# A change to a kernel

A Trainium2 kernel in raw Bass. Each change is traced through the code before it is run; then its result is given, and at the end why.

## The inputs

The reference program's inputs, by name, type and shape:

~~~text
x: float32 [32, 256, 256]
ctx_512: float32 [32, 77, 128]
L0_attn_W_theta: float32 [64, 256]
L0_attn_W_phi: float32 [64, 256]
L0_attn_W_g: float32 [256, 256]
L0_xattn_Wq: float32 [256, 1024]
L0_xattn_Wk: float32 [128, 1024]
L0_xattn_Wv: float32 [128, 1024]
L0_xattn_Wo: float32 [1024, 256]
L0_xattn_bo: float32 [256]
L0_ffn_router_indices: int32 [512, 2]
L0_ffn_routing_weights: float32 [512, 8]
L0_ffn_gate_up_proj: float32 [8, 256, 512]
L0_ffn_gate_up_proj_bias: float32 [8, 512]
L0_ffn_down_proj: float32 [8, 256, 256]
L0_ffn_down_proj_bias: float32 [8, 256]
L1_attn_Wq: float32 [256, 256]
L1_attn_Wk: float32 [256, 256]
L1_attn_Wv: float32 [256, 256]
L1_attn_Wg: float32 [256, 256]
L1_attn_Wgt: float32 [256, 16]
L1_attn_Wo: float32 [256, 256]
L1_xattn_Wq: float32 [256, 256]
L1_xattn_bq: float32 [256]
L1_xattn_Wk: float32 [128, 256]
L1_xattn_bk: float32 [256]
L1_xattn_Wv: float32 [128, 256]
L1_xattn_bv: float32 [256]
L1_ffn_gate_weight: float32 [8, 256]
L1_ffn_ln_gamma: float32 [256]
L1_ffn_ln_beta: float32 [256]
L1_ffn_wi: float32 [8, 256, 1024]
L1_ffn_wo: float32 [8, 1024, 256]
L1_ffn_conf_w1: float32 [128, 256]
L1_ffn_conf_b1: float32 [128]
L1_ffn_conf_w2: float32 [1, 128]
L1_ffn_conf_b2: float32 [1]
L1_ffn_comp_w: float32 [1, 256]
L1_ffn_comp_b: float32 [1]
~~~

## The kernel

This version passes the check below. Parts that the changes do not touch are left out, as marked.

~~~python
from contextlib import ExitStack
import concourse.bass as bass
from concourse import mybir
ALU = mybir.AluOpType
ACT = mybir.ActivationFunctionType
AX = mybir.AxisListType
F32 = mybir.dt.float32
BF16 = mybir.dt.bfloat16
I32 = mybir.dt.int32
P = 128
B, T, D = 32, 256, 256
NT = T // P
# ... lines 13 to 146 left out
def cross_attention(nc, res, ident, half, eps, ctxT, ctx_loaded, wq_d, wk_d, wv_d, wo_d, bo_d):
# ... lines 148 to 154 left out
    with ExitStack() as ctx:
# ... lines 156 to 202 left out
        def _(pool):
# ... lines 204 to 213 left out
            def stage_context(b):
                pool.wait_ge(v_done, b * 2)
                nc.gpsimd.tensor_copy(ctx_cur[:], ctxT[:, b]).then_inc(ctx_ready, 1)
            pool.wait_ge(w_loaded, 80)
            pool.wait_ge(ctx_loaded, 16)
            with pool.Fori(0, B) as b:
                stage_context(b)
# ... lines 221 to 417 left out
        def _(dve):
            def norm_stats(b):
                for t in range(NT):
                    last = nc.vector.bn_stats(st[:, t], res[:, b, t])
                last.then_inc(stats, 1)
                dve.wait_ge(stats, b + 1)
                dve.sem_inc(stats_seen)
                for t in range(NT):
                    last = nc.vector.bn_aggr(mv[:, t], st[:, t])
                last.then_inc(aggr, 1)
# ... lines 428 to 455 left out
            def body(b, more):
# ... lines 457 to 459 left out
                if more:
                    norm_stats(nb)
# ... lines 462 to 478 left out
            norm_stats(0)
# ... lines 480 to 487 left out
def expert_ffn(nc, res, ident, half, eps, idx_d, rw_d, wgu_d, bgu_d, wdn_d, bdn_d):
# ... lines 489 to 491 left out
    with ExitStack() as ctx:
# ... lines 493 to 569 left out
        def _(pe):
# ... lines 571 to 584 left out
            def hidden(e, u, first=False):
                for m in range(2 * KD):
                    if not first:
# ... lines 588 to 591 left out
            def down(e, u, first=False):
                pe.wait_ge(inter_ready, e + 1)
                for t in range(TI):
                    if t % 2 == 0 and not first:
# ... lines 596 to 601 left out
            hidden(0, 0, first=True)
# ... lines 603 to 606 left out
            down(0, 0, first=True)
# ... lines 608 to 693 left out
def gated_retention(nc, res, ident, half, eps, x_w, const):
    H, HD, U = RET_H, RET_D, RET_U
    HT = H // 2
    with ExitStack() as ctx:
# ... lines 698 to 706 left out
        after = sb("after", [P, P])
# ... lines 708 to 781 left out
        def steps(engine, body):
            body(0, prev=False, nxt=True, nxt2=True)
            with engine.Fori(1, B - 2) as b:
                body(b, prev=True, nxt=True, nxt2=True)
            body(B - 2, prev=True, nxt=True, nxt2=False)
            body(B - 1, prev=True, nxt=False, nxt2=False)
# ... lines 788 to 796 left out
        def _(pool):
# ... lines 798 to 844 left out
            def body(b, prev, nxt, nxt2):
# ... lines 846 to 848 left out
                if nxt2:
                    norm_scale(b + 2, True)
                causal(b, 1)
                if nxt2:
# ... lines 853 to 872 left out
        def _(pe):
# ... lines 874 to 958 left out
            def body(b, prev, nxt, nxt2):
# ... lines 960 to 1041 left out
        def _(act):
# ... lines 1043 to 1091 left out
            def body(b, prev, nxt, nxt2):
# ... lines 1093 to 1144 left out
        def _(dve):
            def norm_stats(b):
                for t in range(NT):
                    last = nc.vector.bn_stats(st[:, t], res[:, b, t])
                last.then_inc(stats, 1)
                dve.wait_ge(stats, b + 1)
                dve.sem_inc(seen)
                for t in range(NT):
                    last = nc.vector.bn_aggr(mv[:, t], st[:, t])
                last.then_inc(aggr, 1)
# ... lines 1155 to 1229 left out
            def body(b, prev, nxt, nxt2):
# ... lines 1231 to 1234 left out
                if nxt2:
                    norm_stats(b + 2)
# ... lines 1237 to 1248 left out
                if nxt2:
# ... lines 1250 to 1262 left out
            for b in range(2):
                norm_stats(b)
# ... lines 1265 to 1276 left out
def cross_attention_and_tokens(nc, res, ident, ctxT, wqT_d, bq_d, wk_d, bk_d, wv_d, bv_d, logits, gammaT, betaT, gateT, x5_d, out):
# ... lines 1278 to 1281 left out
    with ExitStack() as ctx:
# ... lines 1283 to 1309 left out
        ctx_cur = sb("ctx_cur", [P, S])
        kT = sb("kT", [P, KD, S])
        kq = sb("kq", [P, KD, S])
        v = sb("v", [S, D])
        nmx = sb("nmx", [P, NT])
        prob = sb("prob", [P, NT, S])
        rsum = sb("rsum", [P, NT])
        rinv = sb("rinv", [P, NT])
        pT = sb("pT", [S, NT, P])
        n5 = sb("n5", [P, NT, D])
        tokT = sb("tokT", [P, KD, T])
        fin = sb("fin", [P, B, NT, D])
        ps_x = psum("ps_x", [P, KD, T])
        ps_k = psum("ps_k", [P, 512])
        ps_kq = psum("ps_kq", [P, 512])
        ps_v = psum("ps_v", [P, 512])
        ps_s = psum("ps_s", [P, 512])
        ps_p = psum("ps_p", [P, 512])
        ps_o = psum("ps_o", [P, NT, D])
        ps_n = psum("ps_n", [P, KD, T])
        k_out, kq_out, s_out = (x[:, 0:2 * S].rearrange("p (k s) -> p k s", k=2) for x in (ps_k, ps_kq, ps_s))
        l_out = ps_k[:, 256:256 + NT * E].rearrange("p (t e) -> p t e", t=NT)
        w_loaded, set_ready, bias_ready, stats, seen, aggr, var_eps, rstd_ready, xn_ready, resid_ready, ctx_ready = map(
            sem, "w_loaded set_ready bias_ready stats seen aggr var_eps rstd_ready xn_ready resid_ready ctx_ready".split())
        xT_done, k_done, kq_done, v_done, s_done, pT_done, o_done, nT_done, l_done = map(
            sem, "xT_done k_done kq_done v_done s_done pT_done o_done nT_done l_done".split())
        xT_ready, k_ready, kq_ready, v_ready, max_ready, exp_ready, pT_ready, inv_ready, res_ready = map(
            sem, "xT_ready k_ready kq_ready v_ready max_ready exp_ready pT_ready inv_ready res_ready".split())
        scale_step, scale_ready, n5_ready, x5_ready, tok_ready, l_ready, x5_out, fin_out = map(
            sem, "scale_step scale_ready n5_ready x5_ready tok_ready l_ready x5_out fin_out".split())
        block = ctx.enter_context(nc.Block())
        def steps(engine, body):
            def parts(b):
                return dict(att=b < B, nxt=b + 1 < B, nxt2=b + 2 < B, sums=1 <= b <= B, x5=2 <= b <= B + 1, tok=b >= 3)
            for b in range(3):
                body(b, **parts(b))
            with engine.Fori(3, B - 2) as b:
                body(b, att=True, nxt=True, nxt2=True, sums=True, x5=True, tok=True)
            for b in range(B - 2, B + 3):
                body(b, **parts(b))
        @block.sync
        def _(sp):
            with nc.allow_non_contiguous_dma("biases, one element a partition"):
                sp.dma_start(bq[:], bq_d.rearrange("(k p) -> p k", p=P)).then_inc(w_loaded, 16)
                sp.dma_start(bk[:], bk_d.rearrange("(k p) -> p k", p=P)).then_inc(w_loaded, 16)
            sp.dma_start(wqT[:], wqT_d.rearrange("(k p) n -> p k n", p=P)).then_inc(w_loaded, 16)
            sp.dma_start(wk[:], wk_d).then_inc(w_loaded, 16)
            sp.dma_start(wv[:], wv_d).then_inc(w_loaded, 16)
            sp.dma_start(bv[:], bv_d.rearrange("(a n) -> a n", a=1).partition_broadcast(S)).then_inc(w_loaded, 16)
            for g in range(B // GROUP):
                group = slice(g * GROUP, (g + 1) * GROUP)
                sp.wait_ge(x5_ready, (g + 1) * GROUP)
                sp.dma_start(x5_d.rearrange("(b t p) d -> p b t d", p=P, t=NT)[:, group], res[:, group]).then_inc(x5_out, 16)
                sp.dma_start(out.rearrange("b (t p) d -> p b t d", p=P)[:, group], fin[:, group]).then_inc(fin_out, 16)
            for s in (x5_out, fin_out):
                sp.wait_ge(s, B // GROUP * 16)
        LOADED = 96
        @block.gpsimd
        def _(pool):
            def stage_context(b):
                pool.wait_ge(v_done, b)
                nc.gpsimd.tensor_copy(ctx_cur[:], ctxT[:, b]).then_inc(ctx_ready, 1)
            def norm_scale(n, lo, hi):
                pool.wait_ge(aggr, n + 1)
                nc.gpsimd.tensor_tensor(veps[:, lo:hi], mv[:, lo:hi, :, 1], eps[:, lo:hi], ALU.add).then_inc(var_eps, 1)
                pool.wait_ge(var_eps, n + 1)
                nc.gpsimd.tensor_tensor(rstd[:, lo:hi], veps[:, lo:hi], half[:, lo:hi], ALU.pow).then_inc(rstd_ready, 1)
            def x5_scales(b, n):
                pool.wait_ge(rstd_ready, n + 1)
                nc.gpsimd.tensor_tensor(r2[:], rstd[:, 1], rstd[:, 1], ALU.mult).then_inc(scale_step, 1)
                pool.wait_ge(scale_step, b * 4 + 1)
                nc.gpsimd.tensor_tensor(v5[:], r2[:], mv[:, 1, :, 1], ALU.mult).then_inc(scale_step, 1)
                pool.wait_ge(scale_step, b * 4 + 2)
                nc.gpsimd.tensor_tensor(v5eps[:], v5[:].unsqueeze(1).to_broadcast([P, 2, NT]), eps_n[:], ALU.add).then_inc(scale_step, 1)
                pool.wait_ge(scale_step, b * 4 + 3)
                nc.gpsimd.tensor_tensor(rn[:], v5eps[:], half[:], ALU.pow).then_inc(scale_step, 1)
                pool.wait_ge(scale_step, b * 4 + 4)
                nc.gpsimd.tensor_tensor(scale_n[:], rn[:], rstd[:, 1].unsqueeze(1).to_broadcast([P, 2, NT]), ALU.mult)\
                    .then_inc(scale_ready, 1)
            def keep_residual(b):
# ... lines 1390 to 1399 stand in the diff
                    keep_residual(b + 2)
            nc.gpsimd.memset(half[:], -0.5)
            nc.gpsimd.memset(eps[:], EPS)
            nc.gpsimd.memset(eps_n[:, 0], EPS)
            nc.gpsimd.memset(eps_n[:, 1], EPS / 4).then_inc(set_ready, 1)
            pool.wait_ge(set_ready, 1)
            stage_context(0)
            for b in range(2):
                norm_scale(b, 0, 1)
                keep_residual(b)
            stage_context(1)
            steps(pool, body)
        @block.tensor
        def _(pe):
            def transpose_x(b):
                pe.wait_ge(xn_ready, b + 1)
                for k in range(KD):
                    for t in range(NT):
                        last = nc.tensor.transpose(ps_x[:, k, t * P:(t + 1) * P], xn[:, t, k * P:(k + 1) * P], ident[:])
                last.then_inc(xT_done, 1)
            def project_k(b):
                pe.wait_ge(ctx_ready, b + 1)
                for m in range(KD):
                    last = nc.tensor.matmul(k_out[:, m], wk[:, m * P:(m + 1) * P], ctx_cur[:], start=True, stop=True)
                last.then_inc(k_done, 1)
            def fold_q(b):
                pe.wait_ge(k_ready, b + 1)
                for m in range(KD):
                    for k in range(KD):
                        last = nc.tensor.matmul(kq_out[:, m], wqT[:, k, m * P:(m + 1) * P], kT[:, k], start=k == 0, stop=k == KD - 1)
                last.then_inc(kq_done, 1)
            def project_v(b):
                nc.tensor.matmul(ps_v[0:S, 0:D], ctx_cur[:], wv[:], start=True, stop=True).then_inc(v_done, 1)
            def scores(b):
                pe.wait_ge(xT_ready, b + 1)
                pe.wait_ge(kq_ready, b + 1)
                for t in range(NT):
                    for k in range(KD):
                        nc.tensor.matmul(s_out[:, t], xT[:, k, t * P:(t + 1) * P], kq[:, k], start=k == 0, stop=False)
                    for k in range(KD):
                        last = nc.tensor.matmul(s_out[:, t], bq_rows[:, k], kT[:, k], start=False, stop=k == KD - 1)
                last.then_inc(s_done, 1)
            def transpose_probs(b):
                pe.wait_ge(exp_ready, b * NT + NT)
                for t in range(NT):
                    last = nc.tensor.transpose(ps_p[0:S, t * P:(t + 1) * P], prob[:, t], ident[:])
                last.then_inc(pT_done, 1)
            def values(b):
                pe.wait_ge(pT_ready, b + 1)
                pe.wait_ge(v_ready, b + 1)
                pe.wait_ge(res_ready, b * NT)
                for t in range(NT):
                    last = nc.tensor.matmul(ps_o[:, t], pT[:, t], v[:], start=True, stop=True)
                last.then_inc(o_done, 1)
            def transpose_n5(b):
                pe.wait_ge(n5_ready, b + 1)
                for k in range(KD):
                    for t in range(NT):
                        last = nc.tensor.transpose(ps_n[:, k, t * P:(t + 1) * P], n5[:, t, k * P:(k + 1) * P], ident[:])
                last.then_inc(nT_done, 1)
            def route_logits(b):
                pe.wait_ge(tok_ready, b + 1)
                for t in range(NT):
                    for k in range(KD):
                        last = nc.tensor.matmul(l_out[:, t], tokT[:, k, t * P:(t + 1) * P], gateT[:, k], start=k == 0, stop=k == KD - 1)
                last.then_inc(l_done, 1)
            def body(b, att, nxt, nxt2, sums, x5, tok):
                if att:
                    scores(b)
                if tok:
                    pe.wait_ge(l_ready, b - 3)
                if nxt:
                    project_k(b + 1)
                if tok:
                    transpose_n5(b - 3)
                if nxt:
                    transpose_x(b + 1)
                if att:
                    transpose_probs(b)
                if nxt:
                    fold_q(b + 1)
                if tok:
                    route_logits(b - 3)
                if att:
                    values(b)
                if nxt:
                    project_v(b + 1)
            pe.wait_ge(w_loaded, LOADED)
            pe.wait_ge(bias_ready, 1)
            transpose_x(0)
            project_k(0)
            fold_q(0)
            project_v(0)
            steps(pe, body)
        @block.scalar
        def _(act):
            def copy_x(b):
                act.wait_ge(xT_done, b + 1)
                nc.scalar.activation(xT[:], ps_x[:], ACT.Copy).then_inc(xT_ready, 1)
            def copy_k(b):
                act.wait_ge(k_done, b + 1)
                for m in range(KD):
                    last = nc.scalar.activation(kT[:, m], k_out[:, m], ACT.Identity, bias=bk[:, m:m + 1])
                last.then_inc(k_ready, 1)
            def copy_kq(b):
                act.wait_ge(kq_done, b + 1)
                nc.scalar.activation(kq[:], kq_out, ACT.Copy).then_inc(kq_ready, 1)
            def exponential(b):
                act.wait_ge(max_ready, b + 1)
                for t in range(NT):
                    nc.scalar.activation(prob[:, t], s_out[:, t], ACT.Exp, bias=nmx[:, t:t + 1],
                                         accum_out=rsum[:, t:t + 1]).then_inc(exp_ready, 1)
            def copy_pT(b):
                act.wait_ge(pT_done, b + 1)
                nc.scalar.activation(pT[:].rearrange("s t i -> s (t i)"), ps_p[0:S, 0:NT * P], ACT.Copy).then_inc(pT_ready, 1)
            def tokens(b):
                act.wait_ge(nT_done, b + 1)
                for k in range(KD):
                    last = nc.scalar.activation(tokT[:, k], ps_n[:, k], ACT.Identity, scale=gammaT[:, k:k + 1], bias=betaT[:, k:k + 1])
                last.then_inc(tok_ready, 1)
            def body(b, att, nxt, nxt2, sums, x5, tok):
                if att:
                    exponential(b)
                if nxt:
                    copy_k(b + 1)
                if tok:
                    tokens(b - 3)
                if att:
                    copy_pT(b)
                if nxt:
                    copy_x(b + 1)
                    copy_kq(b + 1)
            act.wait_ge(w_loaded, LOADED)
            copy_x(0)
            copy_k(0)
            copy_kq(0)
# ... lines 1536 to 1547 stand in the diff
                    if b is not None:
                        for t in range(NT):
                            last = nc.vector.bn_aggr(mv[:, i, t], st[:, i, t])
                last.then_inc(aggr, 1)
            def norm_apply(b):
                dve.wait_ge(rstd_ready, b + 1)
                dve.wait_ge(xT_done, b)
                dve.wait_ge(resid_ready, b)
                for t in range(NT):
                    last = nc.vector.tensor_scalar(xn[:, t], res[:, b, t], mv[:, 0, t, 0:1], rstd[:, 0, t:t + 1],
                                                   ALU.subtract, ALU.mult)
                last.then_inc(xn_ready, 1)
            def maxima(b):
                dve.wait_ge(s_done, b + 1)
                nc.vector.tensor_reduce(nmx[:], s_out, AX.X, ALU.max, negate=True).then_inc(max_ready, 1)
            def copy_v(b):
                dve.wait_ge(v_done, b + 1)
                nc.vector.tensor_tensor(v[:], ps_v[0:S, 0:D], bv[:], ALU.add).then_inc(v_ready, 1)
            def invert_sums(b):
                dve.wait_ge(exp_ready, b * NT + NT)
                nc.vector.reciprocal(rinv[:], rsum[:]).then_inc(inv_ready, 1)
            def add_out(b):
                dve.wait_ge(inv_ready, b + 1)
                dve.wait_ge(resid_ready, b + 1)
                dve.wait_ge(o_done, b + 1)
                for t in range(NT):
                    nc.vector.scalar_tensor_tensor(res[:, b, t], ps_o[:, t], rinv[:, t:t + 1], res[:, b, t],
                                                   ALU.mult, ALU.add).then_inc(res_ready, 1)
            def x5_apply(b):
                def scaled(dst, factor):
                    for t in range(NT):
                        last = nc.vector.tensor_scalar(dst[t], res[:, b, t], mv[:, 1, t, 0:1], factor[:, t:t + 1],
                                                       ALU.subtract, ALU.mult)
                    return last
                dve.wait_ge(scale_ready, b + 1)
                scaled([fin[:, b, t] for t in range(NT)], scale_n[:, 1])
                dve.wait_ge(nT_done, b)
                scaled([n5[:, t] for t in range(NT)], scale_n[:, 0]).then_inc(n5_ready, 1)
                scaled([res[:, b, t] for t in range(NT)], rstd[:, 1]).then_inc(x5_ready, 1)
            def copy_logits(b):
                dve.wait_ge(l_done, b + 1)
                nc.vector.tensor_copy(logits[:, bass.ds(b * NT, NT)], l_out).then_inc(l_ready, 1)
# ... lines 1590 to 1601 stand in the diff
                    copy_logits(b - 3)
                if att:
                    add_out(b)
                if nxt:
                    copy_v(b + 1)
                if nxt2:
                    norm_apply(b + 2)
# ... lines 1609 to 1615 stand in the diff
def route(nc, ones, logits, before, table_d, capacity):
    NTILE, E = logits.shape[1], logits.shape[2]
    NONE = 1 << 20
    with ExitStack() as ctx:
        def sb(name, shape, dt=F32):
            return ctx.enter_context(nc.sbuf_tensor("G_" + name, shape, dt))
        def sem(name):
            return ctx.enter_context(nc.semaphore("G_" + name))
        none = sb("none", [P, E * capacity // P, 2], I32)
        no_i = sb("no_i", [P, E], I32)
        no = sb("no", [P, E])
        no8 = sb("no8", [P, E])
        top = sb("top", [P, NTILE])
        is_top = sb("is_top", [P, NTILE, E])
        cand = sb("cand", [P, NTILE, E])
        first = sb("first", [P, NTILE])
        onehot = sb("onehot", [P, NTILE, E])
        shifted = sb("shifted", [P, NTILE, E])
        expo = sb("expo", [P, NTILE, E])
        esum = sb("esum", [P, NTILE])
        prob = sb("prob", [P, NTILE])
        run = [sb(f"run{i}", [P, NTILE, E]) for i in range(2)]
        tot = sb("tot", [P, NTILE, E])
        offset = sb("offset", [P, NTILE, E])
        ahead = sb("ahead", [P, NTILE, E])
        rank = sb("rank", [P, NTILE])
        over = sb("over", [P, NTILE])
        slot = sb("slot", [P, NTILE])
        slot_i = sb("slot_i", [P, NTILE], I32)
        entry = sb("entry", [P, NTILE, 2], I32)
        ps_in = ctx.enter_context(nc.psum_tensor("G_ps_in", [P, NTILE, E], F32))
        ps_tot = ctx.enter_context(nc.psum_tensor("G_ps_tot", [P, NTILE, E], F32))
        consts, none_out, chain, shifted_ready, expo_ready, onehot_ready, counted, entry_ready, scattered = map(
            sem, "consts none_out chain shifted_ready expo_ready onehot_ready counted entry_ready scattered".split())
        block = ctx.enter_context(nc.Block())
        @block.gpsimd
        def _(pool):
            nc.gpsimd.iota(none[:], [[0, E * capacity // P], [0, 2]], base=NONE, channel_multiplier=0).then_inc(consts, 1)
            nc.gpsimd.iota(no_i[:], [[1, E]], base=0, channel_multiplier=0).then_inc(consts, 1)
            nc.gpsimd.iota(entry[:, :, 0], [[P, NTILE]], base=0, channel_multiplier=1).then_inc(consts, 1)
            pool.wait_ge(none_out, 16)
            pool.wait_ge(entry_ready, 1)
            for i in range(NTILE):
                nc.gpsimd.indirect_dma_start(out=table_d, out_offset=bass.IndirectOffsetOnAxis(ap=slot_i[:, i:i + 1], axis=0),
                                             in_=entry[:, i], in_offset=None, bounds_check=E * capacity - 1,
                                             oob_is_err=False).then_inc(scattered, 16)
            pool.wait_ge(scattered, 16 * NTILE)
        @block.sync
        def _(sp):
            sp.wait_ge(consts, 3)
            sp.dma_start(table_d.rearrange("(s p) k -> p s k", p=P), none[:]).then_inc(none_out, 16)
            sp.wait_ge(none_out, 16)
        @block.tensor
        def _(pe):
            pe.wait_ge(onehot_ready, 1)
            nc.tensor.matmul(ps_in[:], before[:], onehot[:], start=True, stop=True)
            nc.tensor.matmul(ps_tot[:], ones[:], onehot[:], start=True, stop=True).then_inc(counted, 1)
        @block.scalar
        def _(act):
            act.wait_ge(shifted_ready, 1)
            nc.scalar.activation(expo[:], shifted[:], ACT.Exp).then_inc(expo_ready, 1)
        @block.vector
        def _(dve):
            count = [0]
            def then(ins):
                count[0] += 1
                ins.then_inc(chain, 1)
                dve.wait_ge(chain, count[0])
            def per_tile(x):
                return x[:].unsqueeze(2).to_broadcast([P, NTILE, E])
            def per_expert(x):
                return x[:].unsqueeze(1).to_broadcast([P, NTILE, E])
            dve.wait_ge(consts, 3)
            then(nc.vector.tensor_copy(no[:], no_i[:]))
            nc.vector.tensor_scalar(no8[:], no[:], float(E), None, ALU.add)
            then(nc.vector.tensor_reduce(top[:], logits[:], AX.X, ALU.max))
            nc.vector.tensor_tensor(shifted[:], logits[:], per_tile(top), ALU.subtract).then_inc(shifted_ready, 1)
            then(nc.vector.tensor_tensor(is_top[:], logits[:], per_tile(top), ALU.is_ge))
            then(nc.vector.scalar_tensor_tensor(cand[:], is_top[:], -float(E), per_expert(no8), ALU.mult, ALU.add))
            then(nc.vector.tensor_reduce(first[:], cand[:], AX.X, ALU.min))
            nc.vector.tensor_tensor(onehot[:], per_expert(no), per_tile(first), ALU.is_equal).then_inc(onehot_ready, 1)
# ... lines 1697 to 1713 left out
            then(nc.vector.scalar_tensor_tensor(slot[:], first[:], float(capacity), rank[:], ALU.mult, ALU.add))
            nc.vector.tensor_tensor(slot_i[:], slot[:], over[:], ALU.add).then_inc(entry_ready, 1)
def moe_ffn(nc, ident, half, gammaT, betaT, table_d, x5_d, wi_d, wo_d, out, capacity):
    E, _, I = wi_d.shape
# ... lines 1718 to 1721 left out
    with ExitStack() as ctx:
# ... lines 1723 to 1818 left out
        def _(pe):
# ... lines 1820 to 1825 left out
            def hidden(e, u, m, first):
                if not (first and m < 2):
# ... lines 1828 to 1831 left out
            def down(e, u, first, tiles):
                for t in tiles:
                    if t % 2 == 0 and not first:
# ... lines 1835 to 1843 left out
            def body(e, u, j, first=False, more=True):
                pe.wait_ge(w_in[u], j * 32 + 32)
                pe.wait_ge(tok_ready, e + 1)
                for m in range(MI):
                    hidden(e, u, m, first)
                down(e, u, first, range(TI // 2))
                if more:
                    transpose(e + 1)
                down(e, u, first, range(TI // 2, TI))
            transpose(0)
            body(0, 0, 0, first=True)
# ... lines 1855 to 1878 left out
        def _(dve):
# ... lines 1880 to 1896 left out
            def after(e, u, n, first):
# ... lines 1898 to 1902 left out
                if not first:
# ... lines 1904 to 1960 left out
            before = ctx.enter_context(nc.sbuf_tensor("before", [P, P], F32))
# ... lines 1962 to 2028 left out
~~~

## The check

Each version is built for the chip and then run in the instruction-level simulator with its race detector on. The run must end, and the outputs must be finite and agree with the reference within bounds. A version can fail by a data race, a semaphore race, a deadlock, NaN or inf, wrong values, a read of memory that it has not written, or a refusal by the build. The simulator fills memory that was never written with NaN and refuses most reads of bytes that still belong to an earlier tile.

## Change 1, to the kernel above

~~~diff
--- before.py
+++ after.py
@@ -1390,10 +1390,10 @@
                 pool.wait_ge(xn_ready, b + 1)
                 nc.gpsimd.tensor_copy(res[:, b], xn[:]).then_inc(resid_ready, 1)
             def body(b, att, nxt, nxt2, sums, x5, tok):
+                if nxt2:
+                    stage_context(b + 2)
                 if nxt2 or sums:
                     norm_scale(b + 2, 0 if nxt2 else 1, 2 if sums else 1)
-                if nxt2:
-                    stage_context(b + 2)
                 if sums:
                     x5_scales(b - 1, b + 2)
                 if nxt2:
@@ -1536,12 +1536,13 @@
             steps(act, body)
         @block.vector
         def _(dve):
-            def norm_stats(n, first, last_of):
+            def norm_stats(first, last_of):
                 for i, b in enumerate((first, last_of)):
                     if b is not None:
                         for t in range(NT):
                             last = nc.vector.bn_stats(st[:, i, t], res[:, b, t])
                 last.then_inc(stats, 1)
+            def norm_aggregate(n, first, last_of):
                 dve.wait_ge(stats, n + 1)
                 dve.sem_inc(seen)
                 for i, b in enumerate((first, last_of)):
@@ -1590,12 +1591,16 @@
             def body(b, att, nxt, nxt2, sums, x5, tok):
                 if att:
                     maxima(b)
-                if x5:
-                    x5_apply(b - 2)
+                batches = (b + 2 if nxt2 else None, b - 1 if sums else None)
                 if sums:
                     dve.wait_ge(res_ready, b * NT)
                 if nxt2 or sums:
-                    norm_stats(b + 2, b + 2 if nxt2 else None, b - 1 if sums else None)
+                    norm_stats(*batches)
+                if x5:
+                    x5_apply(b - 2)
+                    dve.wait_ge(x5_ready, b - 1)
+                if nxt2 or sums:
+                    norm_aggregate(b + 2, *batches)
                 if att:
                     invert_sums(b)
                 if tok:
@@ -1609,7 +1614,8 @@
             dve.wait_ge(w_loaded, LOADED)
             nc.vector.tensor_copy(bq_rows[:], bq[:].unsqueeze(2).to_broadcast([P, KD, P])).then_inc(bias_ready, 1)
             for b in range(2):
-                norm_stats(b, b, None)
+                norm_stats(b, None)
+                norm_aggregate(b, b, None)
                 norm_apply(b)
             copy_v(0)
             steps(dve, body)
~~~

### Trace

1. Hunks in order.
   - Pool `body`: `stage_context(b + 2)` (waits `v_done`, writes `ctx_cur`, increments `ctx_ready`) goes ahead of `norm_scale` (`veps`, `rstd`, `aggr`, `var_eps`, `rstd_ready`).
   - Vector helpers: `norm_stats` keeps the `bn_stats` writes of `st` and the `stats` increment. `norm_aggregate` takes the `stats` wait, `seen`, the `bn_aggr` writes of `mv` and `aggr`.
   - Vector `body`: the `res_ready` wait and `norm_stats` go ahead of `x5_apply(b - 2)`, a wait on `x5_ready` is added, then `norm_aggregate`.
   - Vector prologue: two calls replace one.

2. Can the earlier `stage_context` overwrite `ctx_cur` too soon? In body b it waits `v_done` >= b+2, which `project_v(b + 1)` gives. `project_k(b + 1)` precedes that matmul on the tensor queue, and matmuls complete in program order. Both readers are finished; the wait is the guard itself, not the old position.

3. Does that position close a cycle?
   - At b=0 Pool needs `v_done` = 2, from tensor body 0. That body needs `xn_ready` 2 and `ctx_ready` 2 (both from prologues), and `exp_ready` 2, which follows from `maxima(0)` at the head of Vector body 0.
   - For b=10, `v_done` must reach 12. Tensor body 10 needs `xn_ready` 12, `v_ready` 11, `res_ready` 20, `n5_ready` 8 and `l_ready` 7, all from Vector bodies up to 9, plus `maxima(10)`. None needs Pool body 10.
   - Vector's `norm_apply(12)` waits for Pool's `rstd_ready` 13, but `copy_v(11)` ahead of it already waits for `v_done` 12. No cycle appears.
   - At b=29 the staged batch is 31, after which `nxt2` is false.

4. Can Vector body b stall at its new order? `res_ready` >= 2b comes from `add_out(b - 1)` in body b-1. `x5_apply(b - 2)` waits `scale_ready` >= b-1, from Pool body b-1, and `nT_done` >= b-2, from tensor body b. At b=2 that is `scale_ready` 1 and `nT_done` 0. At b=10 it is 9 and 8; `transpose_n5(7)` needs `n5_ready` 8, given in Vector body 9. Pool body b-1 needs `aggr` b+2, from Vector body b-1. All are earlier work or independent of the stalled point.

5. `mv` is the risky buffer: `x5_apply(b - 2)` reads `mv[:, 1]`, and `bn_aggr` then overwrites it. The old `stats` wait stood behind `x5_apply`; now `bn_stats` is issued first, so that wait no longer covers it. The new `dve.wait_ge(x5_ready, b - 1)` does: the last instruction of `x5_apply(b - 2)` makes the count exactly b-1 (1 at b=2, 9 at b=10, 32 at b=33). The Trainium skill's TensorE page gives VectorE a strict FIFO, so the earlier reads precede it.

6. Could Pool still be reading `mv[:, 1]` in `x5_scales(b - 2)` of its body b-1? That read precedes the `scale_ready` increment through the `scale_step` chain, and `x5_apply` waits for it before `norm_aggregate`. For every b from 2 to 32 with a sums aggregate, `x5` is also true. At b=1 no earlier `x5_scales` exists. `mv[:, 0]` was consumed by Pool before `rstd_ready`, which `norm_apply` awaited.

7. Does early `norm_stats` overwrite `st` while the previous `bn_aggr` reads it? Up to b=30 the previous `norm_apply` awaited `rstd_ready`, which follows `aggr`. At b=31 and 32 the `res_ready` wait (62, 64) sits before `norm_stats`; it is met by `add_out(b - 1)`, queued behind the previous `bn_aggr`. Ordered also at the tail.

8. Are the `bn_stats` inputs right? `res[:, b - 1]` was written by `add_out(b - 1)`, awaited by `res_ready`. `res[:, b + 2]` is changed by `keep_residual` only after `xn_ready` b+3. `x5_apply` writes `res[:, b - 2]`, a different batch.

9. `rstd[:, 1]` and `scale_n`: Pool rewrites them in body b only after `aggr` b+3, issued behind the `x5_ready` wait. `x5_apply` reads values whose producers preceded `scale_ready`.

10. Counts: `stats` and `aggr` each rise once for n=0, 1 and then for b=0 to 32, giving n+1 at each wait. `last` is set in each helper, since either batch exists whenever it is called. Only Vector increments `x5_ready`; sync's waits for multiples of `GROUP` are unaltered. No new tensor or operand kind arises, and `batches` holds the same expressions as before.

11. Forecast: every moved access retains an order. The riskiest is `bn_aggr` on `mv[:, 1]` after `x5_apply`, closed by `dve.wait_ge(x5_ready, b - 1)`. The version is expected to pass.

Verdict before the run: it passes the check (chance of passing: 91 in 100).

### Result

The version passed the check.

## Why change 1 passed

A near version failed with a data race:

~~~text
RaceCondition: Single-core race (core 0)
WRITE(E_mv) without proper synchronization with prior op READ(E_mv) which is DVE instruction #2173, but this WRITE is only synchronized with DVE instructions through #2168.
Prior Instruction I-3760 : DVE TensorScalarPtr out=[dt.float32@res_set:[[16384, 128], [1, 256]]] in=[dt.float32@res_set:[[16384, 128], [1, 256]], dt.float32@E_mv_set+4:[[8, 128], [1, 1]], dt.float32@E_rstd_set+2:[[4, 128], [1, 1]]] op0=AluOpType.subtract reverse0=False op1=AluOpType.mult reverse1=False apply_transpose=False is_tensor_scalar_addr=False is_scalar_tensor_tensor=False is_tensor_tensor_scan=False negate_second_output=False 
[cut]
~~~

From that version to this one:

~~~diff
--- before.py
+++ after.py
@@ -1599,4 +1599,5 @@
                 if x5:
                     x5_apply(b - 2)
+                    dve.wait_ge(x5_ready, b - 1)
                 if nxt2 or sums:
                     norm_aggregate(b + 2, *batches)
~~~

The easiest break is in `mv[:, 1]`: `x5_apply(b - 2)` reads it on Vector, and the `bn_aggr` in `norm_aggregate` overwrites it next on the same engine. In the first kernel `x5_apply` stood before `norm_stats`, so the `stats` wait ahead of `bn_aggr` also covered those reads. The change issues `bn_stats` first, so that wait reaches only work before `x5_apply`.

The near version lacks `dve.wait_ge(x5_ready, b - 1)`. Its message names the earlier read: a `TensorScalarPtr` with `E_mv_set+4`, `E_rstd_set+2` and `res` in place, which is the last `scaled` call, `t` = 0, using `rstd[:, 1]`. It is DVE #2173, while the write was ordered only through #2168. The writer is likely the `bn_aggr` on `mv[:, 1, 0]`; the message as printed names no writing instruction.

The rule comes from the message: here the write of `mv` needs a wait or an explicit drain that covers the earlier read, even on one engine. `x5_ready` is raised by the last `scaled` instruction and reaches b-1 after `x5_apply(b - 2)`, so the wait covers every read. The skill's Vector page measures a stale read after a write on one engine, not this write after a read; the chip without the wait is not run.

The trace in hindsight. The forecast was right, and step 5 decided it: it names `mv[:, 1]`, the `stats` wait that stopped covering the reads, and the new `x5_ready` wait. The near version's message is the same pair of accesses. Recounted: `x5_ready` is 1 at b=2, 9 at b=10 and 32 at b=33; the `res_ready` waits are 62 and 64 at b=31 and 32; `stats` reaches 35 for n=34. The pass settles for the simulator the doubts about `ctx_cur`, a cycle, `st` and `rstd` in steps 2, 3, 7 and 9. Step 6 leaves out Vector's own reads of `mv[:, 0]` in `norm_apply`; the next `norm_stats` is issued after them, so its `stats` wait covers them. No step leans on left-out lines.

To carry over. When same-engine work is moved between an instruction that raises a semaphore and the wait on it, list what the old wait covered, and check that a later increment is awaited, or an explicit drain stands, before the work behind it rewrites a buffer read in the moved work.
